# Moving the gated FFN product from VectorE to ScalarE and GpSimd, shortening the score-variance chain, and merging the output-bias row buffers

A Trainium2 kernel in raw Bass, reviewed for correctness before it was run.

## The reference

~~~python
import numpy as np
import jax
import jax.numpy as jnp
def _softmax(x, axis=-1):
    return jax.nn.softmax(x, axis=axis)
def _gelu(x):
    return jax.nn.gelu(x, approximate=True)
def _silu(x):
    return jax.nn.silu(x)
def _sigmoid(x):
    return jax.nn.sigmoid(x)
def _layernorm(x, axis=-1, eps=1e-05):
    m = jnp.mean(x, axis=axis, keepdims=True)
    v = jnp.var(x, axis=axis, keepdims=True)
    return (x - m) / jnp.sqrt(v + eps)
def _scatter_add(tgt, idx, src, axis=0):
    return tgt.at[idx].add(src)
def _segment_sum(src, seg, n):
    return jax.ops.segment_sum(src, seg, n)
kernel_name = 'mk_seq_postln_d1_jaxref_r4_63a783'
def setup_inputs(seed: int=0):
    np.random.seed(seed)
    _w = jnp.asarray
    def _L0_attn_setup():
        import jax, jax.numpy as jnp
        import numpy as np
        import math
        D_MODEL = 256
        NHEAD = 16
        FACTOR = 5
        key = jax.random.key(seed)
        ks = jax.random.split(key, 9)
        d = D_MODEL
        s = 1.0 / math.sqrt(d)
        x = jax.random.normal(ks[0], (2, 512, d), dtype=jnp.float32)
        Wq = jax.random.normal(ks[1], (d, d), dtype=jnp.float32) * s
        bq = jnp.zeros((d,), dtype=jnp.float32)
        Wk = jax.random.normal(ks[2], (d, d), dtype=jnp.float32) * s
        bk = jnp.zeros((d,), dtype=jnp.float32)
        Wv = jax.random.normal(ks[3], (d, d), dtype=jnp.float32) * s
        bv = jnp.zeros((d,), dtype=jnp.float32)
        Wo = jax.random.normal(ks[4], (d, d), dtype=jnp.float32) * s
        bo = jnp.zeros((d,), dtype=jnp.float32)
        return {'x': x, 'Wq': Wq, 'bq': bq, 'Wk': Wk, 'bk': bk, 'Wv': Wv, 'bv': bv, 'Wo': Wo, 'bo': bo}
    _L0_attn_in = _L0_attn_setup()
    def _L0_ffn_setup():
        import jax, jax.numpy as jnp
        import numpy as np
        DIM = 256
        HIDDEN = 768
        SCALE = 1.0 / 127.0
        def _dequant(w_int, dtype):
            return w_int.astype(dtype) * jnp.asarray(SCALE, dtype)
        key = jax.random.key(seed)
        k_x, k_g, k_u, k_d = jax.random.split(key, 4)
        x = jax.random.normal(k_x, (4, 512, DIM), dtype=jnp.float32)
        w_gate = jax.random.randint(k_g, (HIDDEN, DIM), -127, 128, dtype=jnp.int32)
        w_up = jax.random.randint(k_u, (HIDDEN, DIM), -127, 128, dtype=jnp.int32)
        w_down = jax.random.randint(k_d, (DIM, HIDDEN), -127, 128, dtype=jnp.int32)
        return {'x': x, 'w_gate': w_gate, 'w_up': w_up, 'w_down': w_down}
    _L0_ffn_in = _L0_ffn_setup()
    _d = {'L0_attn_x': _L0_attn_in['x'], 'L0_attn_Wq': _L0_attn_in['Wq'], 'L0_attn_bq': _L0_attn_in['bq'], 'L0_attn_Wk': _L0_attn_in['Wk'], 'L0_attn_bk': _L0_attn_in['bk'], 'L0_attn_Wv': _L0_attn_in['Wv'], 'L0_attn_bv': _L0_attn_in['bv'], 'L0_attn_Wo': _L0_attn_in['Wo'], 'L0_attn_bo': _L0_attn_in['bo'], 'L0_ffn_w_gate': _L0_ffn_in['w_gate'], 'L0_ffn_w_up': _L0_ffn_in['w_up'], 'L0_ffn_w_down': _L0_ffn_in['w_down']}
    _x0 = _d['L0_attn_x']
    _d['L0_attn_x'] = jax.random.normal(jax.random.fold_in(jax.random.key(seed), 1), (16, 512, 256), dtype=_x0.dtype)
    del _x0
    return _d
def reference(L0_attn_x, L0_attn_Wq, L0_attn_bq, L0_attn_Wk, L0_attn_bk, L0_attn_Wv, L0_attn_bv, L0_attn_Wo, L0_attn_bo, L0_ffn_w_gate, L0_ffn_w_up, L0_ffn_w_down):
    def _L0_attn_ref(x, Wq, bq, Wk, bk, Wv, bv, Wo, bo):
        import jax, jax.numpy as jnp
        import numpy as np
        import math
        D_MODEL = 256
        NHEAD = 16
        FACTOR = 5
        B, L, d_model = x.shape
        H = NHEAD
        D = d_model // H
        U = min(L, int(FACTOR * math.log(L)))
        def proj(W, b):
            return (x @ W.T + b).reshape(B, L, H, D).transpose(0, 2, 1, 3)
        Q = proj(Wq, bq)
        K = proj(Wk, bk)
        V = proj(Wv, bv)
        scores = jnp.einsum('bhqd,bhkd->bhqk', Q, K) / math.sqrt(D)
        top_vals, _ = jax.lax.top_k(scores, U)
        thresh = top_vals[..., -1:]
        scores = jnp.where(scores < thresh, -jnp.inf, scores)
        attn = jax.nn.softmax(scores, axis=-1)
        context = jnp.einsum('bhqk,bhkd->bhqd', attn, V)
        context = context.transpose(0, 2, 1, 3).reshape(B, L, d_model)
        return context @ Wo.T + bo
    def _L0_ffn_ref(x, w_gate, w_up, w_down):
        import jax, jax.numpy as jnp
        import numpy as np
        DIM = 256
        HIDDEN = 768
        SCALE = 1.0 / 127.0
        def _dequant(w_int, dtype):
            return w_int.astype(dtype) * jnp.asarray(SCALE, dtype)
        wg = _dequant(w_gate, x.dtype)
        wu = _dequant(w_up, x.dtype)
        wd = _dequant(w_down, x.dtype)
        gate = jnp.einsum('bsd,hd->bsh', x, wg)
        up = jnp.einsum('bsd,hd->bsh', x, wu)
        h = jax.nn.silu(gate) * up
        return jnp.einsum('bsh,dh->bsd', h, wd)
    x = L0_attn_x
    x = _layernorm(x + _L0_attn_ref(x, L0_attn_Wq, L0_attn_bq, L0_attn_Wk, L0_attn_bk, L0_attn_Wv, L0_attn_bv, L0_attn_Wo, L0_attn_bo), axis=-1)
    x = _layernorm(x + _L0_ffn_ref(x, L0_ffn_w_gate, L0_ffn_w_up, L0_ffn_w_down), axis=-1)
    return x
_drawn_inputs = setup_inputs
def setup_inputs(seed=0):
    import zlib
    import numpy as np
    out = dict(_drawn_inputs(seed))
    spreads = {'L0_attn_bq': (0.0, 0.1),
     'L0_attn_bk': (0.0, 0.1),
     'L0_attn_bv': (0.0, 0.1),
     'L0_attn_bo': (0.0, 0.1)}
    factors = {}
    for name, (base, spread) in spreads.items():
        noise = np.random.default_rng([zlib.crc32(name.encode()), seed]).standard_normal(out[name].shape)
        drawn = base * np.exp(spread * noise) if base else spread * noise
        out[name] = jnp.asarray(drawn.astype(out[name].dtype))
    for name, factor in factors.items():
        out[name] = (out[name] * factor).astype(out[name].dtype)
    return out
~~~

## The kernel before

This version passed the check below.

Parts that the change does not touch are left out, as marked.

~~~python
from contextlib import ExitStack
import numpy as np
import concourse.bass as bass
from concourse import mybir
B, L, DM = 16, 512, 256
H, D = 16, 16
HID = 768
TOP = 31
P = 128
C = DM // P
NT = L // P
HG = P // 32
NG = H // HG
NF = HID // P
VW = 32
PAIRS = H * NT // 2
GP = PAIRS // NG
TILES = 2 * PAIRS
SCALE = float(D) ** -0.5
DEQ = float(np.float32(1.0 / 127.0))
EPS = 1e-5
GONE = -3.0e38
Z = 1.8
NB = 8
BW = L // NB
NC = NB * 8
RANKS = 24
LEAST = TOP - RANKS
TINY = 1.0e-30
STATS = 1
SPLIT = 2
FINISH = 3
CHECK = 4
PROB = 5
TURN = 6
PV = 7
CTX_T, OUT_PROJ, X1_T, FFN0, DOWN = 8, 10, 14, 16, 28
FFN_SLOTS = {FFN0 + 2 * f: f for f in range(NF)}
CTX_SLOT = PV
PROJ_SLOTS = {1: 0, 3: 1, 5: 2}
AHEAD = 2
# ... lines 42 to 44 left out
ALU = mybir.AluOpType
ACT = mybir.ActivationFunctionType
# ... lines 47 to 51 left out
def build(nc, xT, x, wqT, wkT, wvT, woT, bq, bk, bv, bo, wgT, wuT, wdT, ident_in, ranks_in, out):
    with ExitStack() as ctx:
        def sb(name, shape, dt=F32):
            return ctx.enter_context(nc.sbuf_tensor(name, shape, dt))
        def ps(name, shape):
            return ctx.enter_context(nc.psum_tensor(name, shape, F32))
        def sem(name):
            return ctx.enter_context(nc.semaphore(name))
        ident = sb("ident", [P, P])
        ones = sb("ones", [1, P])
        wqk = [sb(f"w{n}", [P, C, NG, HG, 32]) for n in "qk"]
        bqk = [sb(f"b{n}", [P, NG]) for n in "qk"]
        wv = sb("wv", [P, C, DM])
        wo = sb("wo", [P, C, DM])
        bvc = sb("bvc", [P, C])
        brow = sb("brow", [1, DM])
        bor = sb("bor", [1, DM])
        wint = sb("wint", [P, 3, C * HID], I32)
        wg = sb("wg", [P, C, HID])
        wu = sb("wu", [P, C, HID])
        wd = sb("wd", [P, NF, DM])
        minus_half = sb("minus_half", [P, NT])
        half = sb("half", [P, 2])
        xTs = sb("xTs", [P, C, L])
        xs = sb("xs", [P, NT, DM])
        QKT = [sb(f"{n}T", [P, NG, L]) for n in "QK"]
        V = sb("V", [P, NT, H, VW])
        ctxs = sb("ctxs", [P, NT, H, D])
        ctxr = sb("ctxr", [P, L])
        rden = sb("rden", [P, NT, HG])
        ctxT = sb("ctxT", [P, C, L])
        res = sb("res", [P, NT, DM])
        stats = sb("stats", [P, NT, 6])
        mv = sb("mv", [P, NT, 2])
        veps = sb("veps", [P, NT])
        rstd = sb("rstd", [P, NT])
        mrstd = sb("mrstd", [P, NT])
        shift = sb("shift", [P, NT])
        x1 = sb("x1", [P, NT, DM])
        x1T = sb("x1T", [P, C, L])
        th = sb("th", [P, L])
        hgs = sb("hgs", [P, L])
        hT = sb("hT", [P, NF, L])
        outs = sb("outs", [P, NT, DM])
        S = sb("S", [P, 8, 2, L])
        W = sb("W", [P, L])
        Y = sb("Y", [P, 2, L])
        junk = sb("junk", [P, 4, L], BF16)
        ssum = sb("ssum", [P, 4, 2])
        ssq = sb("ssq", [P, 4, 2])
        msq = sb("msq", [P, 2])
        var = sb("var", [P, 2])
        zvar = sb("zvar", [P, 2, 2])
        zsd = sb("zsd", [P, 8, 2])
        cnt = sb("cnt", [P, 4, 2])
        mean = sb("mean", [P, 2, 2])
        guess = sb("guess", [P, 4, 2])
        top = sb("top", [P, 8, 2, 8])
        cand = sb("cand", [P, 2, 2, NB, 8])
        left = sb("left", [P, 2, NC])
        best = sb("best", [P, 2, RANKS])
        hit = sb("hit", [P, 2, RANKS])
        counts = sb("counts", [P, RANKS])
        hidden = sb("hidden", [P, 2])
        flag = sb("flag", [P, 2, 2])
        flag_i = sb("flag_i", [1, 2, 4], I32)
        onesc = sb("onesc", [P, 1])
# ... lines 119 to 122 left out
        E = sb("E", [P, 4, 2, L])
        keep = sb("keep", [P, 2, L])
        Pm = sb("Pm", [P, 2, 2, L])
        PT = sb("PT", [P, 2, 2, L])
        S_ps = [ps(f"S_ps{a}", [P, L]) for a in range(2)]
        PT_ps = [ps(f"PT_ps{a}", [P, L]) for a in range(2)]
        ctxT_ps = ps("ctxT_ps", [P, L])
        side_ps = [ps(f"side_ps{a}", [P, L]) for a in range(2)]
        work_ps = ps("work_ps", [P, L])
        w_loaded = sem("w_loaded")
        ffn_loaded = sem("ffn_loaded")
        xT_loaded = sem("xT_loaded")
        x_loaded = sem("x_loaded")
# ... lines 136 to 142 left out
        max_done = sem("max_done")
        dve_step = sem("dve_step")
        general_step = sem("general_step")
        sq_done = sem("sq_done")
        var_done = sem("var_done")
        half_set = sem("half_set")
        sd_step = sem("sd_step")
# ... lines 150 to 166 left out
        ctxT_done = sem("ctxT_done")
        ctxT_copied = sem("ctxT_copied")
        brow_done = sem("brow_done")
        brow_copied = sem("brow_copied")
        oproj_done = sem("oproj_done")
        res_done = sem("res_done")
        stats_done = sem("stats_done")
        mv_done = sem("mv_done")
        ln_step = sem("ln_step")
        mrstd_done = sem("mrstd_done")
        x1_done = sem("x1_done")
        x1T_done = sem("x1T_done")
        x1T_copied = sem("x1T_copied")
        gate_done = sem("gate_done")
        th_done = sem("th_done")
        hg_done = sem("hg_done")
        h_done = sem("h_done")
        down_done = sem("down_done")
        out_done = sem("out_done")
        stored = sem("stored")
        N_W = 15
        block = ctx.enter_context(nc.Block())
        def wait_apart(eng, s, value):
            eng.wait_ge(s, value)
            eng.nop(nofuse=True)
        @block.sync
        def _(sp):
            def load_xT(b):
                sp.dma_start(xTs[:, :, :], xT[b].rearrange("(c p) t -> p c t", p=P)).then_inc(xT_loaded, 16)
            def load_x(b):
                sp.dma_start(xs[:, :, :], x[b].rearrange("(n p) d -> p n d", p=P)).then_inc(x_loaded, 16)
# ... lines 198 to 219 left out
                sp.wait_ge(out_done, b * NT)
                store(b - 1)
            sp.wait_ge(proj_done, 12)
            load_xT(1)
            with sp.Fori(1, B - 1) as b:
                steps(b, False)
            steps(B - 1, True)
            sp.wait_ge(out_done, B * NT)
            store(B - 1)
            sp.wait_ge(stored, 16 * (B + 1))
            sp.wait_ge(xT_loaded, 16 * (B + 1))
        @block.scalar
        def _(act):
            act.dma_start(ident[:, :], ident_in).then_inc(w_loaded, 16)
            act.dma_start(wo[:, :, :], woT.rearrange("(c p) n -> p c n", p=P)).then_inc(ffn_loaded, 16)
            act.dma_start(bor[:, :], bo.rearrange("(a n) -> a n", a=1)).then_inc(ffn_loaded, 16)
            for i, w in enumerate((wgT, wuT, wdT)):
                act.dma_start(wint[:, i, :].rearrange("p (c n) -> p c n", n=w.shape[1]),
                              w.rearrange("(c p) n -> p c n", p=P)).then_inc(ffn_loaded, 16)
            def project_copy(G, grp, what):
                act.wait_ge(proj_done, 3 * G + what + 1)
                if what < 2:
                    nc.scalar.activation(QKT[what][:, grp, :], work_ps[:, :], ACT.Identity,
                                         bias=bqk[what][:, grp:grp + 1]).then_inc(proj_copied, 1)
                else:
                    nc.scalar.activation(V[:, :, grp * HG:(grp + 1) * HG, 0:D],
                                         work_ps[:, 0:NT * HG * D].rearrange("p (n h d) -> p n h d", n=NT, h=HG),
                                         ACT.Copy).then_inc(proj_copied, 1)
            def copy_scores(T, n, k, first):
                for a in range(2):
                    act.wait_ge(scores_done, T + a + 1)
                    if not (first and k < 8):
                        act.wait_ge(p_done, T + a - 15)
                    if not (first and k < 4):
                        act.wait_ge(var_done, n - 3)
                    nc.scalar.activation(S[:, k % 8, a, :], S_ps[a][:, :], ACT.Copy,
                                         accum_out=ssum[:, k % 4, a:a + 1]).then_inc(s_copied, 1)
            def sum_squares(T, k, first):
                for a in range(2):
                    act.wait_ge(s_copied, T + a + 1)
                    if not (first and k < 1):
                        act.wait_ge(sq_done, T + a - 1)
                    nc.scalar.activation(junk[:, a, :], S[:, k % 8, a, :], ACT.Square,
                                         scale=Z / float(np.sqrt(L)), accum_out=ssq[:, k % 4, a:a + 1]).then_inc(sq_done, 1)
            def count_below(T0, n, j, first, k):
                for a in range(2):
                    act.wait_ge(guess_done, n + 1)
                    if not (first and k < SPLIT + 1):
                        act.wait_ge(cnt_done, T0 + a - 1)
                    if not (first and k < SPLIT + 4):
                        act.wait_ge(flag_done, n - 3)
                    nc.scalar.activation(junk[:, 2 + a, :], S[:, j % 8, a, :], ACT.Sign,
                                         bias=guess[:, j % 4, a:a + 1], scale=-1.0,
                                         accum_out=cnt[:, j % 4, a:a + 1]).then_inc(cnt_done, 1)
            def exponentials(T0, n, j, first, k):
                for a in range(2):
                    act.wait_ge(nmax_done, n + 1)
                    if not (first and k < SPLIT + 4):
                        act.wait_ge(p_done, T0 + a - 7)
                    nc.scalar.activation(E[:, j % 4, a, :], S[:, j % 8, a, :], ACT.Exp,
                                         bias=nmax[:, j % 8, a:a + 1], scale=SCALE).then_inc(exp_done, 1)
            def normalised(b, i, dst, done):
                act.wait_ge(mrstd_done, (b - 1) * 4 + 2 * i + 2)
                for t in range(NT):
                    nc.scalar.activation(dst[:, t, :], res[:, t, :], ACT.Identity, bias=shift[:, t:t + 1],
                                         scale=rstd[:, t:t + 1]).then_inc(done, 1)
            def slots(b, first, rest):
                for k in range(PAIRS):
                    T = b * TILES + 2 * k
                    n = b * PAIRS + k
                    if k % GP == CTX_SLOT and not (first and k < GP) and not (rest and k >= GP):
                        act.wait_ge(pv_done, b * PAIRS + k - CTX_SLOT)
                        nc.scalar.activation(ctxr[:, :], ctxT_ps[:, :], ACT.Copy).then_inc(raw_copied, 1)
                    if not rest:
                        copy_scores(T, n, k, first)
                    if due(CHECK, k, first, rest):
                        act.wait_ge(flag_summed, n - CHECK + 1)
                        if not (first and k < CHECK + 2):
                            act.wait_ge(thr_done, n - CHECK - 1)
                        nc.scalar.activation(flag_i[0:1, (k - CHECK) % 2, 0:3], work_ps[0:1, 0:3],
                                             ACT.Copy).then_inc(flag_copied, 1)
                    if not rest:
                        sum_squares(T, k, first)
                    if due(SPLIT, k, first, rest):
                        exponentials(T - 2 * SPLIT, n - SPLIT, (k - SPLIT) % PAIRS, first, k)
                    if not first and k - 1 in FFN_SLOTS:
                        act.wait_ge(gate_done, (b - 1) * NF + FFN_SLOTS[k - 1] + 1)
                        nc.scalar.activation(th[:, :], side_ps[0][:, :], ACT.Tanh, scale=0.5).then_inc(th_done, 1)
                    if due(SPLIT, k, first, rest):
                        count_below(T - 2 * SPLIT, n - SPLIT, (k - SPLIT) % PAIRS, first, k)
                    if due(TURN, k, first, rest):
                        for a in range(2):
                            act.wait_ge(pT_done, T - 2 * TURN + a + 1)
                            if not (first and k < TURN + 2):
                                act.wait_ge(pv_done, b * PAIRS + k - TURN - 1)
                            nc.scalar.activation(PT[:, (k - TURN) % 2, a, :], PT_ps[a][:, :],
                                                 ACT.Copy).then_inc(pT_copied, 1)
                    if not rest and k % GP in PROJ_SLOTS:
                        m = k // GP + AHEAD
                        project_copy(b * NG + m, m % NG, PROJ_SLOTS[k % GP])
                    if first:
                        continue
                    if k == OUT_PROJ + 3:
                        normalised(b, 0, x1, x1_done)
                    if k == DOWN + 3:
                        act.wait_ge(stored, 16 * b)
                        normalised(b, 1, outs, out_done)
                    if k == CTX_T:
                        for i in range(2):
                            act.wait_ge(ctxT_done, b * 2 - 1 + i)
                            nc.scalar.activation(ctxT[:, :, i * 2 * P:(i + 1) * 2 * P]
                                                 .rearrange("p c (n t) -> p n c t", n=2),
                                                 side_ps[i][:, :].rearrange("p (n c t) -> p n c t", n=2, c=C),
                                                 ACT.Copy).then_inc(ctxT_copied, 1)
                    if k == X1_T:
                        for i in range(2):
                            act.wait_ge(x1T_done, b * 2 - 1 + i)
                            nc.scalar.activation(x1T[:, :, i * 2 * P:(i + 1) * 2 * P]
                                                 .rearrange("p c (n t) -> p n c t", n=2),
                                                 side_ps[i][:, :].rearrange("p (n c t) -> p n c t", n=2, c=C),
                                                 ACT.Copy).then_inc(x1T_copied, 1)
            act.wait_ge(consts_done, 3)
            act.wait_ge(w_loaded, 16 * N_W + 16)
            for G in range(AHEAD):
                for what in range(3):
                    project_copy(G, G, what)
            slots(0, True, False)
            act.wait_ge(brow_done, 1)
            nc.scalar.activation(brow[:, :], side_ps[0][0:1, 0:DM], ACT.Copy).then_inc(brow_copied, 1)
            with act.Fori(1, B) as b:
                slots(b, False, False)
            slots(B, False, True)
        @block.tensor
        def _(pe):
# ... lines 354 to 420 left out
            def slots(b, first, rest):
                for k in range(PAIRS):
                    T = b * TILES + 2 * k
# ... lines 424 to 448 left out
            def tail(b, k):
# ... lines 450 to 459 left out
                if k == OUT_PROJ:
                    for i in range(2):
                        pe.wait_ge(ctxT_copied, b * 2 - 1 + i)
                        for n in range(2):
                            t = 2 * i + n
                            o = side_ps[i][:, n * DM:(n + 1) * DM]
                            for c in range(C):
                                nc.tensor.matmul(o, ctxT[:, c, t * P:(t + 1) * P], wo[:, c, :],
                                                 start=(c == 0), stop=False)
                            mm = nc.tensor.matmul(o, ones[:, :], brow[:, :], start=False, stop=True)
                        mm.then_inc(oproj_done, 1)
                if k == X1_T:
                    pe.wait_ge(x1_done, b * NT)
                    for i in range(2):
                        for n in range(2):
                            for c in range(C):
                                tr = nc.tensor.transpose(side_ps[i][:, (n * C + c) * P:(n * C + c + 1) * P],
                                                         x1[:, 2 * i + n, c * P:(c + 1) * P], ident[:, :])
                        tr.then_inc(x1T_done, 1)
                if k in FFN_SLOTS:
                    f = FFN_SLOTS[k]
                    if f == 0:
                        pe.wait_ge(x1T_copied, b * 2)
                    else:
                        pe.wait_ge(h_done, (b - 1) * NF + f)
                    for i, w in enumerate((wg, wu)):
                        for c in range(C):
                            mm = nc.tensor.matmul(side_ps[i][:, :], w[:, c, f * P:(f + 1) * P], x1T[:, c, :],
                                                  start=(c == 0), stop=(c == C - 1))
                    mm.then_inc(gate_done, 1)
                if k in (DOWN, DOWN + 1):
                    pe.wait_ge(h_done, b * NF)
                    i = k - DOWN
                    for n in range(2):
                        t = 2 * i + n
                        for f in range(NF):
                            mm = nc.tensor.matmul(side_ps[i][:, n * DM:(n + 1) * DM],
                                                  hT[:, f, t * P:(t + 1) * P], wd[:, f, :],
                                                  start=(f == 0), stop=(f == NF - 1))
                    mm.then_inc(down_done, 1)
            pe.wait_ge(consts_done, 3)
            pe.wait_ge(w_loaded, 16 * N_W + 16)
            pe.wait_ge(xT_loaded, 16)
            for G in range(AHEAD):
                for what in range(3):
                    if G + what:
                        pe.wait_ge(proj_copied, 3 * G + what)
                    project_products(G, what)
            slots(0, True, False)
            pe.wait_ge(ffn_loaded, 16 * 5)
            for c in range(C):
                nc.tensor.matmul(side_ps[0][0:1, 0:DM], bvc[:, c:c + 1], wo[:, c, :], start=(c == 0), stop=False)
            nc.tensor.matmul(side_ps[0][0:1, 0:DM], ones[:, 0:1], bor[:, :],
                             start=False, stop=True).then_inc(brow_done, 1)
            pe.wait_ge(brow_copied, 1)
            pe.wait_ge(deq_done, 3)
            with pe.Fori(1, B) as b:
                slots(b, False, False)
            slots(B, False, True)
        @block.vector
        def _(dve):
            steps = [0]
            def mark(ins):
                ins.then_inc(dve_step, 1)
                steps[0] += 1
                return steps[0]
            def row_max(T, k, a):
                wait_apart(dve, s_copied, T + a + 1)
                nc.vector.max(top[:, k % 8, a, :], S[:, k % 8, a, :]).then_inc(max_done, 1)
            def statistics(T, n, j, step):
                if step == 0:
                    dve.wait_ge(sq_done, T + 2)
                    mark(nc.vector.tensor_scalar(mean[:, j % 2, :], ssum[:, j % 4, :], 1.0 / L, None, ALU.mult))
                    statistics.msq = mark(nc.vector.scalar_tensor_tensor(
                        out=msq[:, :], in0=ssum[:, j % 4, :], scalar=-(Z / L) ** 2, in1=ssum[:, j % 4, :],
                        op0=ALU.mult, op1=ALU.mult))
                if step == 1:
                    dve.wait_ge(dve_step, statistics.msq)
                    statistics.var = mark(nc.vector.tensor_tensor(var[:, :], ssq[:, j % 4, :], msq[:, :], ALU.add))
                if step == 2:
                    dve.wait_ge(dve_step, statistics.var)
                    nc.vector.tensor_scalar(zvar[:, j % 2, :], var[:, :], 0.0, None, ALU.max).then_inc(var_done, 1)
            y_written, cand_written = [0, 0], [0, 0]
            def below(T0, n, j, a, first, k):
                dve.wait_ge(guess_done, n + 1)
                if cand_written[a]:
                    dve.wait_ge(dve_step, cand_written[a])
                y_written[a] = mark(nc.vector.scalar_tensor_tensor(
                    out=Y[:, a, :], in0=S[:, j % 8, a, :], scalar=guess[:, j % 4, a:a + 1], in1=S[:, j % 8, a, :],
                    op0=ALU.is_lt, op1=ALU.mult))
            def candidates(j, a):
                for g in range(NB):
                    dve.wait_ge(dve_step, y_written[a])
                    mx = nc.vector.max(cand[:, j % 2, a, g, :], Y[:, a, g * BW:(g + 1) * BW])
                cand_written[a] = mark(mx)
            def finish(T0, j, cands, between):
                c, sorted_to = j % 2, list(cands)
                for r in range(3):
                    for a in range(2):
                        src = cand[:, c, a, :, :].rearrange("p g e -> p (g e)") if r == 0 else left[:, a, :]
                        if sorted_to[a]:
                            dve.wait_ge(dve_step, sorted_to[a])
                        sorted_to[a] = mark(nc.vector.max(best[:, a, 8 * r:8 * r + 8], src))
                    between()
                    for a in range(2 if r < 2 else 0):
                        src = cand[:, c, a, :, :].rearrange("p g e -> p (g e)") if r == 0 else left[:, a, :]
                        dve.wait_ge(dve_step, sorted_to[a])
                        sorted_to[a] = mark(nc.vector.match_replace(
                            out=left[:, a, :], in_to_replace=best[:, a, 8 * r:8 * r + 8], in_values=src,
                            imm_value=GONE))
                    if r < 2:
                        between()
                h = mark(nc.vector.tensor_reduce(hidden[:, :], cand[:, c, :, :, 7], mybir.AxisListType.X, ALU.max))
                for a in range(2):
                    dve.wait_ge(cnt_done, T0 + a + 1)
                    dve.wait_ge(dve_step, sorted_to[a])
                    sorted_to[a] = mark(nc.vector.scalar_tensor_tensor(
                        out=hit[:, a, :], in0=counts[:, :], scalar=cnt[:, j % 4, a:a + 1], in1=best[:, a, :],
                        op0=ALU.is_equal, op1=ALU.mult, accum_out=thr[:, j % 8, a:a + 1]))
                between()
                dve.wait_ge(dve_step, max(sorted_to[1], h))
                nc.vector.scalar_tensor_tensor(out=flag[:, c, :], in0=hidden[:, :], scalar=TINY, in1=thr[:, j % 8, :],
                                               op0=ALU.max, op1=ALU.is_gt).then_inc(flag_done, 1)
            def general(j, a):
                dve.sem_clear(general_step)
                n = 0
                largest = top[:, j % 8, a, :]
                for r in range(3):
# ... lines 588 to 592 left out
                    largest = gtop[:, r, :]
                    nc.vector.max(largest, W[:, :]).then_inc(general_step, 1)
                    n += 1
                    dve.wait_ge(general_step, n)
                nc.vector.tensor_copy(thr[:, j % 8, a:a + 1], gtop[:, 2, TOP - 25:TOP - 24]).then_inc(general_step, 1)
                dve.wait_ge(general_step, n + 1)
            def check(n, j):
                wait_apart(dve, flag_copied, n + 1)
                either = dve.value_load(flag_i[0:1, j % 2, 2:3], min_val=0, max_val=2 * P)
                with dve.If(either > 0):
                    for a in range(2):
                        flagged = dve.value_load(flag_i[0:1, j % 2, a:a + 1], min_val=0, max_val=P)
                        with dve.If(flagged > 0):
                            general(j, a)
                nc.vector.tensor_copy(limit[:, j % 8, :], thr[:, j % 8, :]).then_inc(thr_done, 1)
            def normalise(grp, G):
                turned = work_ps[:, :].rearrange("p (n h v) -> p n h v", n=NT, h=HG)
                dve.wait_ge(turned_done, G)
                nc.vector.reciprocal(rden[:, :, :], turned[:, :, :, D]).then_inc(rden_done, 1)
                dve.wait_ge(rden_done, G)
                nc.vector.tensor_tensor(ctxs[:, :, grp * HG:(grp + 1) * HG, :], turned[:, :, :, 0:D],
                                        rden[:, :, :].unsqueeze(3).to_broadcast([P, NT, HG, D]),
                                        ALU.mult).then_inc(ctx_taken, 1)
            def residual(b, i, ready, base):
                src = base[:, :, :]
                for h in range(2):
                    dve.wait_ge(ready, b * 2 - 1 + h)
                    nc.vector.tensor_tensor(res[:, 2 * h:2 * h + 2, :],
                                            side_ps[h][:, :].rearrange("p (n d) -> p n d", n=2),
                                            src[:, 2 * h:2 * h + 2, :], ALU.add).then_inc(res_done, 1)
                n0 = (b - 1) * 4 + 2 * i
                for t in range(NT):
                    dve.wait_ge(res_done, n0 + 1 + t // 2)
                    nc.vector.bn_stats(stats[:, t, :], res[:, t, :]).then_inc(stats_done, 1)
                for t in range(NT):
                    wait_apart(dve, stats_done, (b - 1) * 2 * NT + i * NT + t + 1)
                    nc.vector.bn_aggr(mv[:, t, :], stats[:, t, :]).then_inc(mv_done, 1)
            def slots(b, first, rest):
                if not first:
# ... lines 632 to 635 left out
                for k in range(PAIRS):
                    T = b * TILES + 2 * k
# ... lines 638 to 646 left out
                    def long_step(i):
                        if i < 2 and stats_due:
                            row_max(stats_pair[0], stats_pair[2], i)
                            statistics(*stats_pair, i + 1)
                        if 2 <= i < 4 and split_due:
                            below(*split_pair, i - 2, first, k)
                        if 4 <= i and split_due:
                            candidates(split_pair[2], i - 4)
                    if stats_due:
                        statistics(*stats_pair, 0)
                    at = [0]
                    def between():
# ... lines 659 to 662 left out
                    else:
                        for i in range(6):
                            between()
                    if due(CHECK, k, first, rest):
                        check(n - CHECK, (k - CHECK) % PAIRS)
                    if first:
                        continue
                    if k == OUT_PROJ + 1:
                        dve.wait_ge(x_loaded, b * 16)
                        residual(b, 0, oproj_done, xs)
                    if k - 1 in FFN_SLOTS:
                        n = (b - 1) * NF + FFN_SLOTS[k - 1] + 1
                        dve.wait_ge(th_done, n)
                        nc.vector.scalar_tensor_tensor(out=hgs[:, :], in0=th[:, :], scalar=1.0, in1=side_ps[0][:, :],
                                                       op0=ALU.add, op1=ALU.mult).then_inc(hg_done, 1)
                        dve.wait_ge(hg_done, n)
                        nc.vector.scalar_tensor_tensor(out=hT[:, FFN_SLOTS[k - 1], :], in0=hgs[:, :], scalar=0.5,
                                                       in1=side_ps[1][:, :], op0=ALU.mult,
                                                       op1=ALU.mult).then_inc(h_done, 1)
                    if k == DOWN + 2:
                        residual(b, 1, down_done, x1)
            for t in (*wqk, *bqk):
                nc.vector.memset(t[:], 0.0).then_inc(pads_zero, 1)
            nc.vector.memset(onesc[:, :], 1.0)
            nc.vector.memset(ones[:, :], 1.0).then_inc(consts_done, 1)
            nc.vector.memset(V[:, :, :, D:VW], 0.0).then_inc(consts_done, 1)
            dve.wait_ge(consts_done, 2)
            nc.vector.memset(V[:, :, :, D:D + 1], 1.0).then_inc(consts_done, 1)
            slots(0, True, False)
            with dve.Fori(1, B) as b:
                slots(b, False, False)
            slots(B, False, True)
        @block.gpsimd
        def _(pool):
            def keep_top(T0, n, j, first, k):
                for a in range(2):
                    wait_apart(pool, thr_done, n + 1)
                    if not (first and k == PROB):
                        wait_apart(pool, p_done, T0 + a - 1)
                    nc.gpsimd.tensor_scalar(keep[:, a, :], S[:, j % 8, a, :], limit[:, j % 8, a:a + 1], None,
                                            ALU.is_ge).then_inc(keep_done, 1)
            def probabilities(T0, j, first, k):
                for a in range(2):
                    pool.wait_ge(keep_done, T0 + a + 1)
                    pool.wait_ge(exp_done, T0 + a + 1)
                    if not (first and k < PROB + 2):
                        pool.wait_ge(pT_done, T0 + a - 3)
                    nc.gpsimd.tensor_tensor(Pm[:, j % 2, a, :], E[:, j % 4, a, :], keep[:, a, :],
                                            ALU.mult).then_inc(p_done, 1)
            def guess_threshold(n, j):
                pool.wait_ge(var_done, n + 1)
                nc.gpsimd.tensor_tensor(zsd[:, j % 8, :], zvar[:, j % 2, :], half[:, :], ALU.pow).then_inc(sd_step, 1)
                pool.wait_ge(sd_step, n + 1)
                nc.gpsimd.tensor_tensor(guess[:, j % 4, :], zsd[:, j % 8, :], mean[:, j % 2, :],
                                        ALU.add).then_inc(guess_done, 1)
            def layer_norm(b, i):
                n = (b - 1) * 2 + i
                wait_apart(pool, mv_done, (n + 1) * NT)
                nc.gpsimd.tensor_scalar(veps[:, :], mv[:, :, 1], EPS, None, ALU.add).then_inc(ln_step, 1)
                pool.wait_ge(ln_step, 2 * n + 1)
                nc.gpsimd.tensor_tensor(rstd[:, :], veps[:, :], minus_half[:, :], ALU.pow).then_inc(ln_step, 1)
                wait_apart(pool, ln_step, 2 * n + 2)
                nc.gpsimd.tensor_tensor(mrstd[:, :], mv[:, :, 0], rstd[:, :], ALU.mult).then_inc(mrstd_done, 1)
                wait_apart(pool, mrstd_done, 2 * n + 1)
                nc.gpsimd.tensor_scalar(shift[:, :], mrstd[:, :], -1.0, None, ALU.mult).then_inc(mrstd_done, 1)
            def slots(b, first, rest):
                for k in range(PAIRS):
                    T = b * TILES + 2 * k
                    if due(PROB, k, first, rest):
                        keep_top(T - 2 * PROB, b * PAIRS + k - PROB, (k - PROB) % PAIRS, first, k)
                    if due(STATS, k, first, rest):
                        guess_threshold(b * PAIRS + k - STATS, (k - STATS) % PAIRS)
                        j = (k - STATS) % PAIRS
                        wait_apart(pool, max_done, T - 2 * STATS + 2)
                        nc.gpsimd.tensor_scalar(nmax[:, j % 8, :], top[:, j % 8, :, 0], -SCALE, None,
                                                ALU.mult).then_inc(nmax_done, 1)
                    if due(PROB, k, first, rest):
                        probabilities(T - 2 * PROB, (k - PROB) % PAIRS, first, k)
                    if first:
                        continue
                    if k == OUT_PROJ + 2:
                        layer_norm(b, 0)
                    if k == DOWN + 3:
                        layer_norm(b, 1)
            nc.gpsimd.memset(minus_half[:, :], -0.5)
            nc.gpsimd.memset(half[:, :], 0.5).then_inc(half_set, 1)
            pool.wait_ge(half_set, 1)
            nc.gpsimd.memset(outs[:, :, :], 0.0).then_inc(stored, 16)
            pool.wait_ge(ffn_loaded, 16 * 5)
            for i, w in enumerate((wg, wu, wd)):
                nc.gpsimd.tensor_scalar(w[:, :, :].rearrange("p a n -> p (a n)"), wint[:, i, :], DEQ, None,
                                        ALU.mult).then_inc(deq_done, 1)
            slots(0, True, False)
            with pool.Fori(1, B) as b:
                slots(b, False, False)
            slots(B, False, True)
_INS = ["xT", "x", "wqT", "wkT", "wvT", "woT", "bq", "bk", "bv", "bo", "wgT", "wuT", "wdT", "ident", "ranks"]
def kernel(L0_attn_x, L0_attn_Wq, L0_attn_bq, L0_attn_Wk, L0_attn_bk, L0_attn_Wv, L0_attn_bv, L0_attn_Wo,
# ... lines 761 to 763 left out
    laid_out = {
        "xT": L0_attn_x.transpose(0, 2, 1), "x": L0_attn_x,
        "wqT": L0_attn_Wq.T, "wkT": L0_attn_Wk.T, "wvT": L0_attn_Wv.T, "woT": L0_attn_Wo.T,
        "bq": L0_attn_bq.reshape(NG, HG, D).transpose(1, 2, 0), "bk": L0_attn_bk.reshape(NG, HG, D).transpose(1, 2, 0),
        "bv": L0_attn_bv.reshape(C, P).T, "bo": L0_attn_bo,
        "wgT": L0_ffn_w_gate.T, "wuT": L0_ffn_w_up.T, "wdT": L0_ffn_w_down.T,
        "ident": np.eye(P, dtype=np.float32),
        "ranks": np.tile(L - 2 * np.arange(TOP - 1, LEAST - 1, -1, dtype=np.float32), (P, 1)),
    }
    nc = _bacc.Bacc("TRN2", target_bir_lowering=False, num_devices=1)
    arrays, args = {}, []
    for name in _INS:
        a = np.ascontiguousarray(laid_out[name])
        arrays[f"in_{name}"] = a
        args.append(nc.dram_tensor(f"in_{name}", a.shape, mybir.dt.from_np(a.dtype), kind="ExternalInput").ap())
    out = nc.dram_tensor("out", (B, L, DM), F32, kind="ExternalOutput").ap()
# ... lines 780 to 783 left out
~~~

## The change

The change takes work off VectorE. ScalarE copies half of the up projection from PSUM into a new SBUF buffer `ups`, and GpSimd forms `hT` from `hgs` and `ups`. The variance step writes `zvar` directly: the squares are scaled by a slightly larger `ZQ`, so the difference stays positive without a clamp. The output bias is now loaded straight into `brow`, which frees `bor` and makes room for `ups`.

~~~diff
--- before.py
+++ after.py
@@ -20,8 +20,9 @@
 DEQ = float(np.float32(1.0 / 127.0))
 EPS = 1e-5
 GONE = -3.0e38
 Z = 1.8
+ZQ = Z * 1.001
 NB = 8
 BW = L // NB
 NC = NB * 8
 RANKS = 24
@@ -64,9 +65,8 @@
         wv = sb("wv", [P, C, DM])
         wo = sb("wo", [P, C, DM])
         bvc = sb("bvc", [P, C])
         brow = sb("brow", [1, DM])
-        bor = sb("bor", [1, DM])
         wint = sb("wint", [P, 3, C * HID], I32)
         wg = sb("wg", [P, C, HID])
         wu = sb("wu", [P, C, HID])
         wd = sb("wd", [P, NF, DM])
@@ -89,8 +89,9 @@
         shift = sb("shift", [P, NT])
         x1 = sb("x1", [P, NT, DM])
         x1T = sb("x1T", [P, C, L])
         th = sb("th", [P, L])
+        ups = sb("ups", [P, L])
         hgs = sb("hgs", [P, L])
         hT = sb("hT", [P, NF, L])
         outs = sb("outs", [P, NT, DM])
         S = sb("S", [P, 8, 2, L])
@@ -99,9 +100,8 @@
         junk = sb("junk", [P, 4, L], BF16)
         ssum = sb("ssum", [P, 4, 2])
         ssq = sb("ssq", [P, 4, 2])
         msq = sb("msq", [P, 2])
-        var = sb("var", [P, 2])
         zvar = sb("zvar", [P, 2, 2])
         zsd = sb("zsd", [P, 8, 2])
         cnt = sb("cnt", [P, 4, 2])
         mean = sb("mean", [P, 2, 2])
@@ -178,8 +178,9 @@
         x1T_done = sem("x1T_done")
         x1T_copied = sem("x1T_copied")
         gate_done = sem("gate_done")
         th_done = sem("th_done")
+        up_copied = sem("up_copied")
         hg_done = sem("hg_done")
         h_done = sem("h_done")
         down_done = sem("down_done")
         out_done = sem("out_done")
@@ -231,9 +232,9 @@
         @block.scalar
         def _(act):
             act.dma_start(ident[:, :], ident_in).then_inc(w_loaded, 16)
             act.dma_start(wo[:, :, :], woT.rearrange("(c p) n -> p c n", p=P)).then_inc(ffn_loaded, 16)
-            act.dma_start(bor[:, :], bo.rearrange("(a n) -> a n", a=1)).then_inc(ffn_loaded, 16)
+            act.dma_start(brow[:, :], bo.rearrange("(a n) -> a n", a=1)).then_inc(ffn_loaded, 16)
             for i, w in enumerate((wgT, wuT, wdT)):
                 act.dma_start(wint[:, i, :].rearrange("p (c n) -> p c n", n=w.shape[1]),
                               w.rearrange("(c p) n -> p c n", p=P)).then_inc(ffn_loaded, 16)
             def project_copy(G, grp, what):
@@ -259,9 +260,9 @@
                     act.wait_ge(s_copied, T + a + 1)
                     if not (first and k < 1):
                         act.wait_ge(sq_done, T + a - 1)
                     nc.scalar.activation(junk[:, a, :], S[:, k % 8, a, :], ACT.Square,
-                                         scale=Z / float(np.sqrt(L)), accum_out=ssq[:, k % 4, a:a + 1]).then_inc(sq_done, 1)
+                                         scale=ZQ / float(np.sqrt(L)), accum_out=ssq[:, k % 4, a:a + 1]).then_inc(sq_done, 1)
             def count_below(T0, n, j, first, k):
                 for a in range(2):
                     act.wait_ge(guess_done, n + 1)
                     if not (first and k < SPLIT + 1):
@@ -304,8 +305,9 @@
                         exponentials(T - 2 * SPLIT, n - SPLIT, (k - SPLIT) % PAIRS, first, k)
                     if not first and k - 1 in FFN_SLOTS:
                         act.wait_ge(gate_done, (b - 1) * NF + FFN_SLOTS[k - 1] + 1)
                         nc.scalar.activation(th[:, :], side_ps[0][:, :], ACT.Tanh, scale=0.5).then_inc(th_done, 1)
+                        nc.scalar.activation(ups[:, :], side_ps[1][:, :], ACT.Copy, scale=0.5).then_inc(up_copied, 1)
                     if due(SPLIT, k, first, rest):
                         count_below(T - 2 * SPLIT, n - SPLIT, (k - SPLIT) % PAIRS, first, k)
                     if due(TURN, k, first, rest):
                         for a in range(2):
@@ -508,9 +510,9 @@
             slots(0, True, False)
             pe.wait_ge(ffn_loaded, 16 * 5)
             for c in range(C):
                 nc.tensor.matmul(side_ps[0][0:1, 0:DM], bvc[:, c:c + 1], wo[:, c, :], start=(c == 0), stop=False)
-            nc.tensor.matmul(side_ps[0][0:1, 0:DM], ones[:, 0:1], bor[:, :],
+            nc.tensor.matmul(side_ps[0][0:1, 0:DM], ones[:, 0:1], brow[:, :],
                              start=False, stop=True).then_inc(brow_done, 1)
             pe.wait_ge(brow_copied, 1)
             pe.wait_ge(deq_done, 3)
             with pe.Fori(1, B) as b:
@@ -534,12 +536,10 @@
                         out=msq[:, :], in0=ssum[:, j % 4, :], scalar=-(Z / L) ** 2, in1=ssum[:, j % 4, :],
                         op0=ALU.mult, op1=ALU.mult))
                 if step == 1:
                     dve.wait_ge(dve_step, statistics.msq)
-                    statistics.var = mark(nc.vector.tensor_tensor(var[:, :], ssq[:, j % 4, :], msq[:, :], ALU.add))
-                if step == 2:
-                    dve.wait_ge(dve_step, statistics.var)
-                    nc.vector.tensor_scalar(zvar[:, j % 2, :], var[:, :], 0.0, None, ALU.max).then_inc(var_done, 1)
+                    nc.vector.tensor_tensor(zvar[:, j % 2, :], ssq[:, j % 4, :], msq[:, :],
+                                            ALU.add).then_inc(var_done, 1)
             y_written, cand_written = [0, 0], [0, 0]
             def below(T0, n, j, a, first, k):
                 dve.wait_ge(guess_done, n + 1)
                 if cand_written[a]:
@@ -674,12 +674,8 @@
                         n = (b - 1) * NF + FFN_SLOTS[k - 1] + 1
                         dve.wait_ge(th_done, n)
                         nc.vector.scalar_tensor_tensor(out=hgs[:, :], in0=th[:, :], scalar=1.0, in1=side_ps[0][:, :],
                                                        op0=ALU.add, op1=ALU.mult).then_inc(hg_done, 1)
-                        dve.wait_ge(hg_done, n)
-                        nc.vector.scalar_tensor_tensor(out=hT[:, FFN_SLOTS[k - 1], :], in0=hgs[:, :], scalar=0.5,
-                                                       in1=side_ps[1][:, :], op0=ALU.mult,
-                                                       op1=ALU.mult).then_inc(h_done, 1)
                     if k == DOWN + 2:
                         residual(b, 1, down_done, x1)
             for t in (*wqk, *bqk):
                 nc.vector.memset(t[:], 0.0).then_inc(pads_zero, 1)
@@ -739,8 +735,14 @@
                     if due(PROB, k, first, rest):
                         probabilities(T - 2 * PROB, (k - PROB) % PAIRS, first, k)
                     if first:
                         continue
+                    if k - 1 in FFN_SLOTS:
+                        n = (b - 1) * NF + FFN_SLOTS[k - 1] + 1
+                        pool.wait_ge(hg_done, n)
+                        pool.wait_ge(up_copied, n)
+                        nc.gpsimd.tensor_tensor(hT[:, FFN_SLOTS[k - 1], :], hgs[:, :], ups[:, :],
+                                                ALU.mult).then_inc(h_done, 1)
                     if k == OUT_PROJ + 2:
                         layer_norm(b, 0)
                     if k == DOWN + 3:
                         layer_norm(b, 1)
~~~

## The check

The check is the build for the chip, then a run in the instruction-level simulator with its race detector on. The run must end, and the outputs must be finite and agree with the reference within bounds. The ways it can end:

A. it passes
B. a data race: two accesses to the same memory (SBUF, PSUM or DRAM) that nothing orders, a PSUM bank conflict among them
C. a semaphore race: a wait that different increments can meet, or an increment or clear that is not ordered with a wait and can change what the wait sees
D. deadlock or hang: instructions wait on each other for ever, whether the build finds the cycle, the simulator stops, or the run times out
E. NaN or inf turns up in an output or on the way
F. wrong values: finite, but they differ from the reference by more than the check allows
G. a read of memory that was never written or still holds another tile's data, or an access out of bounds
H. the build refuses the kernel: no space, an operand or instruction that the hardware rules do not allow, or a check of the builder such as low-precision accumulation
I. the chip stops the program with an error

## The review, before the run

**SBUF space.** `ups` adds 2048 B per partition; `bor` returns 1024 B and `var` a few bytes. Summing the visible tensors, and taking the four elided allocations as `thr`, `limit`, `nmax` and `gtop`, the large buffers come to 210,944 B. The small ones add about 1,664 B with 32-byte padding. The Trainium skill's SBUF page leaves about 208 KiB (212,992 B) after the DMA scratch. That leaves roughly 380 B, so it fits narrowly and depends on the padding. Keeping `bor` would not have fitted.

**`ups`, `th`, `hgs`, `side_ps`.**
- ScalarE writes `th` and `ups` after `gate_done`, which the last up matmul raises, so both banks are complete.
- GpSimd waits on `hg_done` and `up_copied` before the product. It raises `h_done` once per f.
- PE writes the next gate/up pair only after `pe.wait_ge(h_done, (b - 1) * NF + f)`. Transitively this covers the Tanh read, the VectorE read of `side_ps[0]`, the ScalarE read of `side_ps[1]`, and the reads of `hgs` and `ups`.
- DOWN waits for `h_done` at `b * NF`, and six products per batch give exactly that.
- `hT[f]` is rewritten only after a later `gate_done`, which PE raises after the previous batch's DOWN matmuls.
- VectorE on `side_ps[0]` and ScalarE on `side_ps[1]` use separate 2 KiB banks. GpSimd touches SBUF only.

**Deadlock.** At odd slot k GpSimd waits at the end of its slot for VectorE's `hgs` of slot k. That needs ScalarE's Tanh, which needs `nmax_done` and `p_done` from GpSimd slot k-1. VectorE's `below` needs `guess_done` from GpSimd slot k-1. PE consumes `h_done` at slot k+1. No edge runs backwards. The final `rest` pass also reaches the product, since only `first` skips it.

**`brow`.** The DMA is covered by `ffn_loaded` at 80 (five DMAs). PE reads `brow`, then `brow_done` releases the ScalarE overwrite.

**Variance.**
- `var_done` still rises once per pair, now at step 1; step 2 is empty.
- The `zvar` write for pair n follows the previous slot's `below`, which waited for the guess of pair n-2, the earlier reader of the same half.
- `mean` finishes before `zvar`, because step 1 waits for the later `msq` mark.
- Dropping one mark shifts the `dve_step` numbers consistently, as they are counted while tracing. The elided lines at the head of `slots` could not be checked.

**Numerics.** `zvar` is about Z²·var + 0.002·Z²·E[s²], far above fp32 rounding, so `pow` 0.5 sees no negative. The guess moves slightly; a row whose count leaves 7..30 still goes to `general`. The FFN value is (tanh(g/2)+1)·g·(0.5·up), which equals silu(g)·up. `ACT.Copy` with an immediate scale matches the skill's statement that ScalarE multiplies by a constant through ACTIVATE.

**Least trusted place: `msq`.** It is a single buffer. The old step 2 waited for `statistics.var`, so the read of `msq` was known complete before the next slot rewrote it. That wait is gone.

In steady state, `candidates` waits for `y_written`, a mark later than the `zvar` instruction, and so restores the order. In the first batch, slot 1 has no split work. Slot 2 then writes `msq` after only a `sq_done` wait on ScalarE, and `copy_scores` does not wait for `var_done` while k < 4. The pair (slot 1 `zvar` reads `msq`, slot 2 writes it) rests on VectorE's program order alone.

The skill's VectorE page says a same-engine read after write needs a semaphore. This is a write after read on an in-order pipe, which is physically harmless. The code does guard a similar case, with `cand_written` for `Y`, though that wait is largely redundant. A detector that treats every unsignalled same-engine pair as unordered would report it.

A 0.58, B 0.24, C 0.03, D 0.03, E 0.01, F 0.03, G 0.01, H 0.06, I 0.01

Forecast: A

## The result

The version failed with a data race.

~~~text
RaceCondition: Single-core race (core 0)
WRITE(msq) without proper synchronization with prior op READ(msq) which is DVE instruction #12, but this WRITE is only synchronized with DVE instructions through #10.
Prior Instruction I-5485 : DVE TensorTensor wait:S[dve_step]>=2 out=[dt.float32@zvar_set:[[4, 128], [1, 2]]] in=[dt.float32@ssq_set:[[8, 128], [1, 2]], dt.float32@msq_set:[[2, 128], [1, 2]]] op=AluOpType.add  update:S[var_done]++1
Current Instruction I-5491 : DVE TensorScalarPtr out=[dt.float32@msq_set:[[2, 128], [1, 2]]] in=[dt.float32@ssum_set+2:[[8, 128], [1, 2]], -0.000012359619140625, dt.float32@ssum_set+2:[[8, 128], [1, 2]]] op0=AluOpType.mult reverse0=False op1=AluOpType.mult reverse1=False apply_transpose=False is_tensor_scalar_addr=False is_scalar_tensor_tensor=True is_tensor_tensor_scan=False negate_second_output=False  update:S[dve_step]++1
~~~

## The repair

A later version passed the same check. Against the failing version:

~~~diff
--- before.py
+++ after.py
@@ -94,19 +94,19 @@
         hgs = sb("hgs", [P, L])
         hT = sb("hT", [P, NF, L])
         outs = sb("outs", [P, NT, DM])
         S = sb("S", [P, 8, 2, L])
         W = sb("W", [P, L])
         Y = sb("Y", [P, 2, L])
         junk = sb("junk", [P, 4, L], BF16)
         ssum = sb("ssum", [P, 4, 2])
         ssq = sb("ssq", [P, 4, 2])
-        msq = sb("msq", [P, 2])
+        msq = sb("msq", [P, 2, 2])
         zvar = sb("zvar", [P, 2, 2])
         zsd = sb("zsd", [P, 8, 2])
         cnt = sb("cnt", [P, 4, 2])
         mean = sb("mean", [P, 2, 2])
         guess = sb("guess", [P, 4, 2])
         top = sb("top", [P, 8, 2, 8])
         cand = sb("cand", [P, 2, 2, NB, 8])
         left = sb("left", [P, 2, NC])
         best = sb("best", [P, 2, RANKS])
@@ -527,23 +527,23 @@
                 return steps[0]
             def row_max(T, k, a):
                 wait_apart(dve, s_copied, T + a + 1)
                 nc.vector.max(top[:, k % 8, a, :], S[:, k % 8, a, :]).then_inc(max_done, 1)
             def statistics(T, n, j, step):
                 if step == 0:
                     dve.wait_ge(sq_done, T + 2)
                     mark(nc.vector.tensor_scalar(mean[:, j % 2, :], ssum[:, j % 4, :], 1.0 / L, None, ALU.mult))
                     statistics.msq = mark(nc.vector.scalar_tensor_tensor(
-                        out=msq[:, :], in0=ssum[:, j % 4, :], scalar=-(Z / L) ** 2, in1=ssum[:, j % 4, :],
+                        out=msq[:, j % 2, :], in0=ssum[:, j % 4, :], scalar=-(Z / L) ** 2, in1=ssum[:, j % 4, :],
                         op0=ALU.mult, op1=ALU.mult))
                 if step == 1:
                     dve.wait_ge(dve_step, statistics.msq)
-                    nc.vector.tensor_tensor(zvar[:, j % 2, :], ssq[:, j % 4, :], msq[:, :],
+                    nc.vector.tensor_tensor(zvar[:, j % 2, :], ssq[:, j % 4, :], msq[:, j % 2, :],
                                             ALU.add).then_inc(var_done, 1)
             y_written, cand_written = [0, 0], [0, 0]
             def below(T0, n, j, a, first, k):
                 dve.wait_ge(guess_done, n + 1)
                 if cand_written[a]:
                     dve.wait_ge(dve_step, cand_written[a])
                 y_written[a] = mark(nc.vector.scalar_tensor_tensor(
                     out=Y[:, a, :], in0=S[:, j % 8, a, :], scalar=guess[:, j % 4, a:a + 1], in1=S[:, j % 8, a, :],
                     op0=ALU.is_lt, op1=ALU.mult))
~~~

## Which parts matter

Each of these was run through the same check:

- only the part of the repair at lines 103 to 103 (from `msq = sb("msq", [P, 2])`) of the failing version: was refused by the build ("AssertionError: scalar_tensor_tensor free size mismatch: AP[0] has 4 elements per partition, AP[1] has 2 elements per partition /   line 521, in build: @block.vector /   line 687, in _: slots(0, True, False)")
- only the part of the repair at lines 536 to 536 (from `out=msq[:, :], in0=ssum[:, j % 4, :], scalar=-(Z / L) ** 2, in1=ssum[:`) of the failing version: was refused by the build ("IndexError: too many indices for AP: access pattern is 2-dimensional, but 3 were indexed /   line 521, in build: @block.vector /   line 687, in _: slots(0, True, False)")
- only the part of the repair at lines 540 to 540 (from `nc.vector.tensor_tensor(zvar[:, j % 2, :], ssq[:, j % 4, :], msq[:, :]`) of the failing version: was refused by the build ("IndexError: too many indices for AP: access pattern is 2-dimensional, but 3 were indexed /   line 665, in slots: between() /   line 659, in between: long_step(at[0])")
- the repair without its part at lines 103 to 103 (from `msq = sb("msq", [P, 2])`) of the failing version: was refused by the build ("IndexError: too many indices for AP: access pattern is 2-dimensional, but 3 were indexed /   line 521, in build: @block.vector /   line 687, in _: slots(0, True, False)")
- the repair without its part at lines 536 to 536 (from `out=msq[:, :], in0=ssum[:, j % 4, :], scalar=-(Z / L) ** 2, in1=ssum[:`) of the failing version: was refused by the build ("AssertionError: scalar_tensor_tensor free size mismatch: AP[0] has 4 elements per partition, AP[1] has 2 elements per partition /   line 521, in build: @block.vector /   line 687, in _: slots(0, True, False)")
- the repair without its part at lines 540 to 540 (from `nc.vector.tensor_tensor(zvar[:, j % 2, :], ssq[:, j % 4, :], msq[:, :]`) of the failing version: was refused by the build ("AssertionError: tensor_tensor free size mismatch: AP[0] has 2 elements per partition, AP[2] has 4 elements per partition /   line 665, in slots: between() /   line 659, in between: long_step(at[0])")

## Why

**The fault.** `msq` is one buffer, `sb("msq", [P, 2])`, that VectorE rewrites for every pair. The change removed the only wait on the lines shown that proved pair 0's read of `msq` finished before pair 1's write.

**Before the change.** Step 1 added `ssq` and `msq` into `var` and marked the result as `statistics.var`. Step 2 then ran `dve.wait_ge(dve_step, statistics.var)`. That wait was meant for `var`, but it also proved that the reader of `msq` had completed before the next pair's step 0 wrote `msq` again. In the failing version the add writes `zvar` and increments only `var_done`. Step 2 is empty, and no VectorE line shown waits on `var_done`.

**How the message arises.**
- The prior instruction waits for `dve_step` >= 2 and writes `zvar_set` at offset 0. The first two marks are `mean` and `msq` of pair 0, so this is pair 0's add.
- The current instruction reads `ssum_set+2`. In `ssum`, shaped [P, 4, 2], that is `j % 4 == 1`, so this is pair 1's `msq` write.
- Counting the visible VectorE compute instructions gives eight memsets, then `mean` as 9, `msq` as 10, the first `row_max` as 11 and the add as 12. These are the message's #12 and #10.
- "Through #10" is therefore what the add's own wait established: the `msq` write had finished. Nothing after it proves that #12 finished.

**Why no other wait helps.** Before the new write, VectorE waits on `s_copied` and `sq_done`, both raised by ScalarE. ScalarE waits for `var_done` only under `if not (first and k < 4)`, so for pair 1 those increments carry no knowledge of the add. The waits in `below` and `candidates` come only with split work, which trails the statistics. Once that work runs, `dve.wait_ge(dve_step, y_written[a])` waits for a mark later than the add. Later trips look ordered on the lines shown, but no run isolates them.

**The repair.** `msq` becomes [P, 2, 2], and both the write and the read use `j % 2`. Pairs 0 and 1 now use different memory. Half 0 is next written for pair 2. Before that, pair 1's add has waited for pair 1's `statistics.msq`, a mark that follows pair 0's add in VectorE order. `PAIRS` is 32, so the halves keep alternating across batches. This cures the race: the memory is separate, and an existing semaphore wait orders its reuse.

**Which lines matter.** The three lines stand or fall together. Every run with only one or two of them was refused by the build for indexing or size mismatch. Those runs show that the parts must agree in shape; they do not rank them. The FFN move, `ups`, `brow` and `ZQ` are untouched by the repair, and the version that keeps them passed. A VectorE wait on `var_done` for the previous pair before the next `msq` write should also restore the order (not run).

## On a chip

Probably only the checker objects. The Trainium skill describes VectorE's queue as in order, and its VectorE page reports stale data for an unguarded read after a write; this is a write after a read, and on the lines shown the second `row_max` and pair 1's `mean` stand between the two. No page or run shown measures that case.

## The review in hindsight

The review found the place. It named `msq` as least trusted, saw that the wait on `statistics.var` was gone, confined the exposure to the first batch, and noted that `copy_scores` does not wait for `var_done` there. It then chose A at 0.58 against B at 0.24.

The step that went wrong is letting "This is a write after read on an in-order pipe, which is physically harmless." set the forecast. That sentence judges the chip, while the check includes a race detector. A forecast of A needed the detector to accept VectorE program order as an ordering. It stated the opposite possibility in its last sentence and did not let that decide.

The code gave evidence before any run. `keep_top` on GpSimd waits with `wait_apart(pool, p_done, T0 + a - 1)` before rewriting `keep`, which the same engine's `probabilities` reads: a guarded write after read on one engine. ScalarE waits on its own `sq_done` before rewriting `junk`. `below` waits on `cand_written` before rewriting `Y`; the review cited that one and called it "largely redundant". The version before the change, which passed, had the equivalent order for `msq` through the deleted wait.

## What to carry to other kernels

When a change deletes an intermediate step, list every ordering its wait provided, not only the one for the buffer it names. For each single buffer an engine rewrites, find the semaphore wait or explicit drain that proves the last read complete, even when reader and writer are on the same engine; here the detector did not accept VectorE program order as that proof. Check the first trips separately, because the waits that cover the steady state may not run yet. With alternating halves, check which wait before the reuse proves the last read of that half complete.
